# Regrouping the tail of the second mixture-of-experts layer into four portions, and which portions are pre-filled with pad rows

A Trainium2 kernel in raw Bass, reviewed for correctness before it was run.

## The reference

~~~python
import numpy as np
import jax
import jax.numpy as jnp
def _softmax(x, axis=-1):
    return jax.nn.softmax(x, axis=axis)
def _gelu(x):
    return jax.nn.gelu(x, approximate=True)
def _silu(x):
    return jax.nn.silu(x)
def _sigmoid(x):
    return jax.nn.sigmoid(x)
def _layernorm(x, axis=-1, eps=1e-05):
    m = jnp.mean(x, axis=axis, keepdims=True)
    v = jnp.var(x, axis=axis, keepdims=True)
    return (x - m) / jnp.sqrt(v + eps)
def _scatter_add(tgt, idx, src, axis=0):
    return tgt.at[idx].add(src)
def _segment_sum(src, seg, n):
    return jax.ops.segment_sum(src, seg, n)
kernel_name = 'mk_lm_tower_d2_tok_ids512_r4_522131'
def setup_inputs(seed: int=0):
    np.random.seed(seed)
    _w = jnp.asarray
    def _rec_inputs():
        import jax
        import jax.numpy as jnp
        _rk = jax.random.key(seed)
        x = jax.random.randint(jax.random.fold_in(_rk, 1), (64, 256), 0, 8000, jnp.int32)
        return x
    x = _rec_inputs()
    def _L0_tok_setup():
        import jax, jax.numpy as jnp
        import numpy as np
        VOCAB = 8000
        DIM = 128
        PAD_IDX = 0
        key = jax.random.key(seed)
        k_tok, k_w = jax.random.split(key)
        tensor = jax.random.randint(k_tok, (16, 512), 0, VOCAB, dtype=jnp.int64)
        weight = jax.random.normal(k_w, (VOCAB, DIM), dtype=jnp.float32)
        weight = weight.at[PAD_IDX].set(0.0)
        return {'tensor': tensor, 'weight': weight}
    _L0_tok_all = _L0_tok_setup()
    _L0_tok_in = {k: v for k, v in _L0_tok_all.items() if k in ('weight',)}
    del _L0_tok_all
    def _L0_attn_setup():
        import jax, jax.numpy as jnp
        import numpy as np
        DIM = 128
        HEADS = 8
        def _reference_tuple_inner(x, Wqkv, temperature, Wproj, bproj):
            B, N, C = x.shape
            H = temperature.shape[0]
            D = C // H
            qkv = (x @ Wqkv.T).reshape(B, N, 3, H, D).transpose(2, 0, 3, 1, 4)
            q, k, v = (qkv[0], qkv[1], qkv[2])
            q = jax.nn.relu(q)
            k = jax.nn.relu(k)
            ksum = k.sum(axis=2)
            denom = jnp.clip(jnp.einsum('bhnd,bhd->bhn', q, ksum), 100.0)[..., None]
            attn = jnp.einsum('bhnd,bhne->bhde', k, v) * temperature
            attn1 = jnp.einsum('bhnd,bhde->bhne', q, attn)
            out = attn1 / denom
            y = out.transpose(0, 2, 1, 3).reshape(B, N, C) @ Wproj.T + bproj
            return (y, attn1)
        key = jax.random.key(seed)
        k1, k2, k3, k4 = jax.random.split(key, 4)
        head_dim = DIM // HEADS
        scale = head_dim ** (-0.5)
        x = jax.random.normal(k1, (4, 1024, DIM), dtype=jnp.float32)
        Wqkv = jax.random.normal(k2, (3 * DIM, DIM), dtype=jnp.float32) * DIM ** (-0.5)
        temperature = jnp.ones((HEADS, 1, 1), dtype=jnp.float32) * scale
        Wproj = jax.random.normal(k3, (DIM, DIM), dtype=jnp.float32) * DIM ** (-0.5)
        bproj = jnp.zeros((DIM,), dtype=jnp.float32)
        return {'x': x, 'Wqkv': Wqkv, 'temperature': temperature, 'Wproj': Wproj, 'bproj': bproj}
    _L0_attn_all = _L0_attn_setup()
    _L0_attn_in = {k: v for k, v in _L0_attn_all.items() if k in ('Wqkv', 'temperature', 'Wproj', 'bproj')}
    del _L0_attn_all
    def _L0_ffn_setup():
        import jax, jax.numpy as jnp
        import numpy as np
        NUM_EXPERTS = 32
        GROUP_SIZE = 4
        NUM_GROUPS = NUM_EXPERTS // GROUP_SIZE
        C_CAP = 1.0
        key = jax.random.key(seed)
        ks = jax.random.split(key, 5)
        B, S, H = (16, 512, 128)
        D_FF = int(H * 4 * (2.0 / 3.0))
        x = jax.random.normal(ks[0], (B, S, H), dtype=jnp.float32)
        W_router = jax.random.normal(ks[1], (H, NUM_EXPERTS), dtype=jnp.float32) * (1.0 / np.sqrt(H))
        b_router = jnp.zeros((NUM_EXPERTS,), dtype=jnp.float32)
        W_up = jax.random.normal(ks[2], (NUM_GROUPS, H, D_FF), dtype=jnp.float32) * (1.0 / np.sqrt(H))
        b_up = jnp.zeros((NUM_GROUPS, D_FF), dtype=jnp.float32)
        W_down = jax.random.normal(ks[3], (NUM_EXPERTS, D_FF, H), dtype=jnp.float32) * (1.0 / np.sqrt(D_FF))
        b_down = jnp.zeros((NUM_EXPERTS, H), dtype=jnp.float32)
        return {'x': x, 'W_router': W_router, 'b_router': b_router, 'W_up': W_up, 'b_up': b_up, 'W_down': W_down, 'b_down': b_down}
    _L0_ffn_all = _L0_ffn_setup()
    _L0_ffn_in = {k: v for k, v in _L0_ffn_all.items() if k in ('W_router', 'b_router', 'W_up', 'b_up', 'W_down', 'b_down')}
    del _L0_ffn_all
    def _L1_attn_setup():
        import math
        import jax, jax.numpy as jnp
        import numpy as np
        key = jax.random.key(seed)
        ks = jax.random.split(key, 6)
        b, t, e, h = (4, 256, 128, 8)
        x = jax.random.normal(ks[0], (b, t, e), dtype=jnp.float32)
        s = 0.02
        Wq = jax.random.normal(ks[1], (e, e * h), dtype=jnp.float32) * s
        Wk = jax.random.normal(ks[2], (e, e * h), dtype=jnp.float32) * s
        Wv = jax.random.normal(ks[3], (e, e * h), dtype=jnp.float32) * s
        Wo = jax.random.normal(ks[4], (e * h, e), dtype=jnp.float32) * s
        bo = jnp.zeros((e,), dtype=jnp.float32)
        return {'x': x, 'Wq': Wq, 'Wk': Wk, 'Wv': Wv, 'Wo': Wo, 'bo': bo}
    _L1_attn_all = _L1_attn_setup()
    _L1_attn_in = {k: v for k, v in _L1_attn_all.items() if k in ('Wq', 'Wk', 'Wv', 'Wo', 'bo')}
    del _L1_attn_all
    def _L1_ffn_setup():
        import jax, jax.numpy as jnp
        import numpy as np
        B, S, H, E, K = (8, 1024, 128, 8, 2)
        key = jax.random.key(seed)
        ks = jax.random.split(key, 7)
        s_h = 1.0 / np.sqrt(H)
        s_2h = 1.0 / np.sqrt(2 * H)
        return {'x': jax.random.normal(ks[0], (B, S, H), dtype=jnp.float32), 'gate_w': jax.random.uniform(ks[1], (H, E), minval=-s_h, maxval=s_h, dtype=jnp.float32), 'gate_b': jax.random.uniform(ks[2], (E,), minval=-s_h, maxval=s_h, dtype=jnp.float32), 'w1': jax.random.uniform(ks[3], (E, H, 2 * H), minval=-s_h, maxval=s_h, dtype=jnp.float32), 'b1': jax.random.uniform(ks[4], (E, 2 * H), minval=-s_h, maxval=s_h, dtype=jnp.float32), 'w2': jax.random.uniform(ks[5], (E, 2 * H, H), minval=-s_2h, maxval=s_2h, dtype=jnp.float32), 'b2': jax.random.uniform(ks[6], (E, H), minval=-s_2h, maxval=s_2h, dtype=jnp.float32)}
    _L1_ffn_all = _L1_ffn_setup()
    _L1_ffn_in = {k: v for k, v in _L1_ffn_all.items() if k in ('gate_w', 'gate_b', 'w1', 'b1', 'w2', 'b2')}
    del _L1_ffn_all
    return {'x': x, 'L0_tok_weight': _L0_tok_in['weight'], 'L0_attn_Wqkv': _L0_attn_in['Wqkv'], 'L0_attn_temperature': _L0_attn_in['temperature'], 'L0_attn_Wproj': _L0_attn_in['Wproj'], 'L0_attn_bproj': _L0_attn_in['bproj'], 'L0_ffn_W_router': _L0_ffn_in['W_router'], 'L0_ffn_b_router': _L0_ffn_in['b_router'], 'L0_ffn_W_up': _L0_ffn_in['W_up'], 'L0_ffn_b_up': _L0_ffn_in['b_up'], 'L0_ffn_W_down': _L0_ffn_in['W_down'], 'L0_ffn_b_down': _L0_ffn_in['b_down'], 'L1_attn_Wq': _L1_attn_in['Wq'], 'L1_attn_Wk': _L1_attn_in['Wk'], 'L1_attn_Wv': _L1_attn_in['Wv'], 'L1_attn_Wo': _L1_attn_in['Wo'], 'L1_attn_bo': _L1_attn_in['bo'], 'L1_ffn_gate_w': _L1_ffn_in['gate_w'], 'L1_ffn_gate_b': _L1_ffn_in['gate_b'], 'L1_ffn_w1': _L1_ffn_in['w1'], 'L1_ffn_b1': _L1_ffn_in['b1'], 'L1_ffn_w2': _L1_ffn_in['w2'], 'L1_ffn_b2': _L1_ffn_in['b2']}
def reference(x, L0_tok_weight, L0_attn_Wqkv, L0_attn_temperature, L0_attn_Wproj, L0_attn_bproj, L0_ffn_W_router, L0_ffn_b_router, L0_ffn_W_up, L0_ffn_b_up, L0_ffn_W_down, L0_ffn_b_down, L1_attn_Wq, L1_attn_Wk, L1_attn_Wv, L1_attn_Wo, L1_attn_bo, L1_ffn_gate_w, L1_ffn_gate_b, L1_ffn_w1, L1_ffn_b1, L1_ffn_w2, L1_ffn_b2):
    import jax
    import jax.numpy as jnp
    def _L0_tok_ref(tensor, weight):
        import jax, jax.numpy as jnp
        import numpy as np
        VOCAB = 8000
        DIM = 128
        PAD_IDX = 0
        return jnp.take(weight, tensor, axis=0)
    def _L0_attn_ref(x, Wqkv, temperature, Wproj, bproj):
        import jax, jax.numpy as jnp
        import numpy as np
        DIM = 128
        HEADS = 8
        def _reference_tuple_inner(x, Wqkv, temperature, Wproj, bproj):
            B, N, C = x.shape
            H = temperature.shape[0]
            D = C // H
            qkv = (x @ Wqkv.T).reshape(B, N, 3, H, D).transpose(2, 0, 3, 1, 4)
            q, k, v = (qkv[0], qkv[1], qkv[2])
            q = jax.nn.relu(q)
            k = jax.nn.relu(k)
            ksum = k.sum(axis=2)
            denom = jnp.clip(jnp.einsum('bhnd,bhd->bhn', q, ksum), 100.0)[..., None]
            attn = jnp.einsum('bhnd,bhne->bhde', k, v) * temperature
            attn1 = jnp.einsum('bhnd,bhde->bhne', q, attn)
            out = attn1 / denom
            y = out.transpose(0, 2, 1, 3).reshape(B, N, C) @ Wproj.T + bproj
            return (y, attn1)
        return _reference_tuple_inner(x, Wqkv, temperature, Wproj, bproj)[0]
    def _L0_ffn_ref(x, W_router, b_router, W_up, b_up, W_down, b_down):
        import jax, jax.numpy as jnp
        import numpy as np
        NUM_EXPERTS = 32
        GROUP_SIZE = 4
        NUM_GROUPS = NUM_EXPERTS // GROUP_SIZE
        C_CAP = 1.0
        B, S, H = x.shape
        bs = B * S
        E = NUM_EXPERTS
        k = min(int(bs * C_CAP) // E, bs)
        xf = x.reshape(bs, H)
        h = xf @ W_router + b_router
        Sm = jax.nn.softmax(h, axis=-1)
        G_ek, idx_ek = jax.lax.top_k(Sm.T, k)
        tokens = xf[idx_ek]
        D_FF = W_up.shape[-1]
        tok_g = tokens.reshape(NUM_GROUPS, GROUP_SIZE, k, H)
        up = jnp.einsum('gjkh,ghf->gjkf', tok_g, W_up) + b_up[:, None, None, :]
        act = jax.nn.silu(up).reshape(E, k, D_FF)
        Eout = jnp.einsum('ekf,efh->ekh', act, W_down) + b_down[:, None, :]
        weighted = G_ek[..., None] * Eout
        y = jnp.zeros((bs, H), dtype=x.dtype).at[idx_ek.reshape(-1)].add(weighted.reshape(-1, H))
        return y.reshape(B, S, H)
    def _L1_attn_ref(x, Wq, Wk, Wv, Wo, bo):
        import math
        import jax, jax.numpy as jnp
        import numpy as np
        b, t, e = x.shape
        h = Wq.shape[1] // e
        q = (x @ Wq).reshape(b, t, h, e).transpose(0, 2, 1, 3)
        k = (x @ Wk).reshape(b, t, h, e).transpose(0, 2, 1, 3)
        v = (x @ Wv).reshape(b, t, h, e).transpose(0, 2, 1, 3)
        q = q / math.sqrt(e)
        dot = jnp.einsum('bhqe,bhke->bhqk', q, k)
        causal = jnp.tril(jnp.ones((t, t), dtype=bool))
        dot = jnp.where(causal[None, None], dot, -jnp.inf)
        att = jax.nn.softmax(dot, axis=-1)
        out = jnp.einsum('bhqk,bhke->bhqe', att, v)
        out = out.transpose(0, 2, 1, 3).reshape(b, t, h * e)
        return out @ Wo + bo
    def _L1_ffn_ref(x, gate_w, gate_b, w1, b1, w2, b2):
        import jax, jax.numpy as jnp
        import numpy as np
        B, S, H, E, K = (8, 1024, 128, 8, 2)
        logits = jnp.einsum('bsh,he->bse', x, gate_w) + gate_b
        topk_vals, topk_idx = jax.lax.top_k(logits, K)
        topk_weights = jax.nn.softmax(topk_vals, axis=-1)
        mask = jax.nn.one_hot(topk_idx, E, dtype=topk_weights.dtype)
        weights = jnp.einsum('bske,bsk->bse', mask, topk_weights)
        h = jax.nn.relu(jnp.einsum('bsh,ehf->bsef', x, w1) + b1)
        expert_out = jnp.einsum('bsef,efh->bseh', h, w2) + b2
        return jnp.einsum('bseh,bse->bsh', expert_out, weights)
    h = _L0_tok_ref(x, L0_tok_weight)
    h = h + _L0_attn_ref(_layernorm(h, axis=-1), L0_attn_Wqkv, L0_attn_temperature, L0_attn_Wproj, L0_attn_bproj)
    h = h + _L0_ffn_ref(_layernorm(h, axis=-1), L0_ffn_W_router, L0_ffn_b_router, L0_ffn_W_up, L0_ffn_b_up, L0_ffn_W_down, L0_ffn_b_down)
    h = h + _L1_attn_ref(_layernorm(h, axis=-1), L1_attn_Wq, L1_attn_Wk, L1_attn_Wv, L1_attn_Wo, L1_attn_bo)
    h = h + _L1_ffn_ref(_layernorm(h, axis=-1), L1_ffn_gate_w, L1_ffn_gate_b, L1_ffn_w1, L1_ffn_b1, L1_ffn_w2, L1_ffn_b2)
    return h
_drawn_inputs = setup_inputs
def setup_inputs(seed=0):
    import zlib
    import numpy as np
    out = dict(_drawn_inputs(seed))
    spreads = {'L0_attn_temperature': (0.25, 0.6),
     'L0_attn_bproj': (0.0, 0.1),
     'L0_ffn_b_router': (0.0, 0.364),
     'L0_ffn_b_up': (0.0, 0.416),
     'L0_ffn_b_down': (0.0, 0.311),
     'L1_attn_bo': (0.0, 0.1)}
    factors = {'L1_attn_Wq': 8.0, 'L1_attn_Wk': 8.0, 'L1_ffn_b1': 3.947}
    for name, (base, spread) in spreads.items():
        noise = np.random.default_rng([zlib.crc32(name.encode()), seed]).standard_normal(out[name].shape)
        drawn = base * np.exp(spread * noise) if base else spread * noise
        out[name] = jnp.asarray(drawn.astype(out[name].dtype))
    for name, factor in factors.items():
        out[name] = (out[name] * factor).astype(out[name].dtype)
    return out
~~~

## The kernel before

This version passed the check below.

Parts that the change does not touch are left out, as marked.

~~~python
from contextlib import ExitStack
import concourse.bass as bass
from concourse import mybir
F32 = mybir.dt.float32
F16 = mybir.dt.float16
F32R = mybir.dt.float32r
BF16 = mybir.dt.bfloat16
U32 = mybir.dt.uint32
U16 = mybir.dt.uint16
I32 = mybir.dt.int32
ALU = mybir.AluOpType
ACT = mybir.ActivationFunctionType
AX = mybir.AxisListType
P = 128
C = 128
NTOK = 64 * 256
NT = NTOK // P
TG = 4
NG = NT // TG
EPS = 1e-5
H0, D0 = 8, 16
E0 = 32
CAP = NTOK // E0
FF = 341
FCH = (128, 128, FF - 256)
ROW = C + E0
ROWA = ROW + C
NTAB = 3
H1 = 8
E1, F1 = 8, 256
BIG = 1e30
UT = P
PORTS = ((0, 14), (14, 22), (22, 27), (27, 30), (30, 31))
ND = PORTS[-1][1]
NKA = 3
NK = len(PORTS)
XR, WR, YR = 11, 8, 4
REGS = [(g1 - g0) * TG * P + UT for g0, g1 in PORTS]
AREAS = [E1 * (r + UT) for r in REGS]
BASES = [sum(AREAS[:k]) for k in range(NK)]
NUNS = [2 * TG * (g1 - g0) + E1 for g0, g1 in PORTS]
UNIT0 = [sum(NUNS[:k]) for k in range(NK + 1)]
WB = F1 + 2 * C + 2 + C
LAGS = ((0, 1, 2), (0, 1, 3))
END0, ER = UNIT0[NKA], 12
RING = END0 + WR
XW = C + 2
NOWHERE = 1 << 20
def portion(g):
    return [k for k, (g0, g1) in enumerate(PORTS) if g0 <= g < g1][0]
def place_steps():
    steps, at, ends, slot = [], {}, [], 0
    for k, (g0, g1) in enumerate(PORTS):
        lags = LAGS[k >= NKA]
        slot = max(slot, (g1 + 2) * 2 * H1)
        for r in range(NUNS[k] + lags[2]):
            at[slot + r] = len(steps)
            steps.append([UNIT0[k] + r - d if 0 <= r - d < NUNS[k] else None for d in lags])
        slot += NUNS[k] + lags[2]
        ends.append(slot)
    return steps, at, ends
def first(i):
    return isinstance(i, int) and i == 0
class Steps:
    def __init__(self, eng, sem, base=0):
        self.eng, self.sem, self.base, self.n = eng, sem, base, 0
    def done(self, ins):
        ins.then_inc(self.sem, 1)
        self.n += 1
    def wait(self):
        self.eng.wait_ge(self.sem, self.base + self.n)
def lm_tower(nc, x, L0_tok_weight, L0_attn_Wqkv, L0_attn_temperature, L0_attn_Wproj, L0_attn_bproj,
             L0_ffn_W_router, L0_ffn_b_router, L0_ffn_W_up, L0_ffn_b_up, L0_ffn_W_down, L0_ffn_b_down,
             L1_attn_Wq, L1_attn_Wk, L1_attn_Wv, L1_attn_Wo, L1_attn_bo,
             L1_ffn_gate_w, L1_ffn_gate_b, L1_ffn_w1, L1_ffn_b1, L1_ffn_w2, L1_ffn_b2, out):
    with ExitStack() as ctx:
        def sb(name, shape, dt=F32):
            return ctx.enter_context(nc.sbuf_tensor(name, shape, dt))
        def sem(name):
            return ctx.enter_context(nc.semaphore(name))
        bank = [ctx.enter_context(nc.psum_tensor(f"bank{n}", [P, 512], F32)) for n in range(8)]
        tables = [nc.dram_tensor(f"table{k}", (NTOK, ROWA), F32).ap() for k in range(NTAB)]
        h3buf = nc.dram_tensor("h3buf", (NTOK, C), F32).ap()
        sums_b = [t[:, ROW:ROWA].rearrange("(n j p) c -> n p j c", j=2, p=P) for t in tables]
        h3buf_g = h3buf.rearrange("(g j p) c -> g p j c", j=TG, p=P)
        out_g = out.rearrange("b (j p) c -> (b j) p c", p=P).rearrange("(g j) p c -> g p j c", j=TG)
        spread_rows = nc.dram_tensor("spread_rows", (sum(AREAS), XW), F32).ap()
        bundle = nc.dram_tensor("bundle", (E1, P, WB), F32).ap()
        zbuf = nc.dram_tensor("zbuf", (2 * NTOK, C), F32).ap()
        zbuf_g = zbuf.rearrange("(g j p k) c -> g p j (k c)", j=TG, p=P, k=2)
        h3buf_b = h3buf.rearrange("(n j p) c -> n p j c", j=2, p=P)
        tables_g = [t.rearrange("(g j p) c -> g p j c", j=TG, p=P) for t in tables]
        ident = sb("ident", [P, P])
        ones = sb("ones", [P, P])
        head = sb("head", [H0, P])
        headt = sb("headt", [H0, P])
        headc = sb("headc", [P, H0])
        mtemp = sb("mtemp", [P, P])
        temp = sb("temp", [H0, 1])
        junkf = sb("junkf", [P, CAP], I32)
        slotf = sb("slotf", [P, TG], I32)
        tilef = sb("tilef", [P, 1], I32)
        whichi = sb("whichi", [P, E1], I32)
        wqkv_n = sb("wqkv_n", [P, 3, C])
        wproj_n = sb("wproj_n", [P, C])
        wqkvT = sb("wqkvT", [P, 3 * C])
        wprojT = sb("wprojT", [P, C])
        bproj = sb("bproj", [P, C])
        wrout = sb("wrout", [P, E0])
        brout = sb("brout", [P, E0])
        idrow = sb("idrow", [P, P], I32)
        idrowf = sb("idrowf", [P, P])
        ids = sb("ids", [P, NT], U32)
        vo_place = sb("vo_place", [P, 4, 2 * TG * C])
        pr_place = sb("pr_place", [P, 3, 2 * TG * C])
        def group_view(place, k):
            return place[:, k].rearrange("p (q j c) -> p q j c", q=2, j=TG)
        idst = sb("idst", [P, 4, TG], U32)
        xg = vo_place[:, 0:2].rearrange("p k (q j c) -> p (k q) j c", q=2, j=TG)
        st = sb("st", [P, 4, TG, 6])
        mv = sb("mv", [P, 4, TG, 2])
        lnv = sb("lnv", [P, 4, TG])
        rs = sb("rs", [P, 4, TG])
        rt = sb("rt", [P, 4, TG])
        nm = sb("nm", [P, 4, TG])
        xn = group_view(vo_place, 2)
        xT = vo_place[:, 3].rearrange("p (q t) -> p q t", q=2)
        kk = group_view(pr_place, 0)
        vv = sb("vv", [P, 2, TG, C + 1])
        qT = sb("qT", [P, 2, TG * P])
        md = sb("md", [P, 2, 2, C + H0])
        den = sb("den", [P, 2, TG, H0])
        oo = group_view(pr_place, 1)
        oT = pr_place[:, 2].rearrange("p (q t) -> p q t", q=2)
        rows4 = sb("rows4", [P, 4, TG, ROWA])
        def h1_at(g):
            return rows4[:, g % 4, :, ROW:ROWA]
        def x2_at(g):
            return rows4[:, g % 4, :, 0:C]
        x2T = sb("x2T", [P, 2, TG * P])
        lg = sb("lg", [P, 2, TG, E0])
        mx = sb("mx", [P, 2, TG])
        sm = sb("sm", [P, 2, TG])
        bproj3 = sb("bproj3", [P, TG * C], BF16)
        brout3 = sb("brout3", [P, TG * E0], BF16)
        pa = sb("pa", [P, NT, E0])
        kb = sb("kb", [P, NG * P])
        lanes = sb("lanes", [P, P])
        before = sb("before", [P, P])
        slot16 = sb("slot16", [P, CAP], F16)
        slotc = sb("slotc", [P, TG])
        junk = sb("junk", [P, NG * P], BF16)
        half16 = vo_place[:, 0:2].rearrange("p k n -> p (k n)").bitcast(U16)
        thr = sb("thr", [P, 1])
        thrh = sb("thrh", [P, 1])
        thrw = sb("thrw", [P, 2], U32)
        cand = sb("cand", [P, 2])
        keep = sb("keep", [P, 1])
        need = sb("need", [P, 1])
        cnt = sb("cnt", [P, 1])
        cnta = sb("cnta", [P, 1])
        lanesh = mtemp
        lanes16 = sb("lanes16", [P, P], BF16)
        candc = sb("candc", [P, 1])
        quota = sb("quota", [P, 1])
        diag = sb("diag", [E0, 2, E0])
        tq = sb("tq", [P, 2, E0])
        pc = sb("pc", [P, E0, P])
        xg_more = pc[:, 0:4 * TG].rearrange("p (q j) c -> p q j c", q=4)
        w1d = rows4[:].rearrange("p k j c -> p (k j c)")[:, 2 * NTAB * 2 * C:2 * NTAB * 2 * C + E1 * F1].rearrange("p (x f) -> p x f", x=E1)
        w2d = [t[:].rearrange("p q n -> p (q n)").rearrange("p (x k m) -> p x (k m)", x=E1 // 2, k=2) for t in (qT, x2T)]
        def w2d_at(x, k):
            return w2d[x // 4][:, x % 4, k * C:(k + 1) * C]
        def down_at(c):
            return bank[7 if c % 2 else 4][:, (c // 2) * P:(c // 2 + 1) * P]
        def xg_at(g):
            return xg[:, g % 8] if g % 8 < 4 else xg_more[:, g % 8 - 4]
        def probs_of(g):
            return rows4[:, g % 4, :, C:ROW]
        sel = sb("sel", [P, 2, P])
        cum = sb("cum", [P, 2, P])
        base = sb("base", [P, 2])
        edge = sb("edge", [P, 2])
        tab = sb("tab", [P, P + 1], F16)
        from0 = sb("from0", [P, CAP], F16)
        oneh = sb("oneh", [P, CAP], F16)
        tbase = sb("tbase", [P, TG])
        cnt4 = sb("cnt4", [P, TG])
        idx = sb("idx", [P, 4, TG], U32)
        xeT = sb("xeT", [P, TG * P])
        wup = sb("wup", [P, 2, FF])
        bup_n = sb("bup_n", [8, FF])
        bupT = sb("bupT", [P, 3, 8])
        bupg = sb("bupg", [P, 3])
        wdn = sb("wdn", [P, 2, 3, C])
        ac = sb("ac", [P, 3, TG * P])
        gate = sb("gate", [P, 2, TG])
        vvf = vv[:].rearrange("p q j c -> p (q j c)")
        def hd_at(x, k):
            return vvf[:, k * TG * P:(k + 1) * TG * P] if x % 2 else ac[:, k]
        yd = xeT[:].rearrange("p (j c) -> p j c", j=TG)
        b2d = wup[0:E1].rearrange("p q f -> p (q f)")[:, 0:C]
        gTd = wdn[0:E1].rearrange("p q k c -> p (q k c)")[:, 0:TG * P]
# ... lines 204 to 247 left out
        mask = sb("mask", [P, TG, E1], BF16)
        row0 = sb("row0", [P, NK, E1], I32)
        desti = sb("desti", [P, 2, TG], I32)
        dest = sb("dest", [P, 2, TG])
        nextrow = sb("nextrow", [P, NK, E1])
        rk = sb("rk", [P, TG, E1])
        posm = sb("posm", [P, 2, TG, E1])
# ... lines 255 to 257 left out
        padrow = sb("padrow", [P, XW])
        ends = sb("ends", [1, NK, E1], U32)
        ui = sb("ui", [P, NK], I32)
        uf = sb("uf", [P, NK])
        row0f = sb("row0f", [P, NK, E1])
        nun = sb("nun", [P, E1])
        nuni = sb("nuni", [P, E1], U32)
# ... lines 265 to 267 left out
        ur = sb("ur", [P, 1])
        unit_x = sb("unit_x", [P, NK], U32)
        unit_r = sb("unit_r", [P, NK], U32)
        pcf = pc[:].rearrange("p e t -> p (e t)")
        b2s = pcf[:, 3072:4096].rearrange("p (x c) -> p x c", x=E1)
# ... lines 273 to 290 left out
        with ExitStack() as early:
            def sbe(name, shape):
                return early.enter_context(nc.sbuf_tensor(name, shape, F32))
# ... lines 294 to 313 left out
        kv_mm = sem("kv_mm")
        kv_ready = sem("kv_ready")
        q_mm = sem("q_mm")
        q_ready = sem("q_ready")
        kvs_mm = sem("kvs_mm")
        md_ready = sem("md_ready")
        o_mm = sem("o_mm")
        o_ready = sem("o_ready")
        oT_mm = sem("oT_mm")
        oT_ready = sem("oT_ready")
        y_mm = sem("y_mm")
        h1_ready = sem("h1_ready")
        x2_ready = sem("x2_ready")
        x2T_mm = sem("x2T_mm")
        x2T_ready = sem("x2T_ready")
        lg_mm = sem("lg_mm")
        lg_sub = sem("lg_sub")
        lg_exp = sem("lg_exp")
        p_ready = sem("p_ready")
        pa_ready = sem("pa_ready")
        pT_mm = sem("pT_mm")
        pT_ready = sem("pT_ready")
        stored_x = [sem(f"stored_x{p}") for p in range(2)]
        dve_step = sem("dve_step")
        lanes_s = sem("lanes_s")
        pcT_mm = sem("pcT_mm")
        pc_ready = sem("pc_ready")
        bup_mm = sem("bup_mm")
        bup_ready = sem("bup_ready")
        cnt_ready = sem("cnt_ready")
        cnt_act_ready = sem("cnt_act_ready")
        cand_ready = sem("cand_ready")
        cnt_mm = sem("cnt_mm")
        find_step = sem("find_step")
        diag_ready = sem("diag_ready")
        tq_mm = sem("tq_mm")
        tq_ready = sem("tq_ready")
        cum_ready = sem("cum_ready")
        base_mm = sem("base_mm")
        sel_step = sem("sel_step")
        oneh_ready = sem("oneh_ready")
        tab_mm = sem("tab_mm")
        idx_ready = sem("idx_ready")
        xe_in = [sem(f"xe_in{p}") for p in range(2)]
        xeT_mm = sem("xeT_mm")
        xeT_ready = sem("xeT_ready")
        wup_in = [sem(f"wup_in{p}") for p in range(2)]
        wdn_in = [sem(f"wdn_in{p}") for p in range(2)]
        up_mm = sem("up_mm")
        ac_ready = sem("ac_ready")
        dn_mm = sem("dn_mm")
        ye_ready = sem("ye_ready")
        written = [sem(f"written{b}") for b in range(NTAB)]
        w_c = sem("w_c")
        masks_begun = sem("masks_begun")
        mask_set = sem("mask_set")
        wT_mm = sem("wT_mm")
        wT_ready = sem("wT_ready")
        fold_mm = sem("fold_mm")
        fold_ready = sem("fold_ready")
        h2_in = [sem(f"h2_in{p}") for p in range(2)]
        h2_ready = sem("h2_ready")
        hb_ready = sem("hb_ready")
        prep_step = sem("prep_step")
        xn3_ready = sem("xn3_ready")
        xT3_mm = sem("xT3_mm")
        xT3_ready = sem("xT3_ready")
        part_ready = sem("part_ready")
        parts_split = sem("parts_split")
        g_mm = sem("g_mm")
        g_ready = sem("g_ready")
        vo_mm = sem("vo_mm")
        vo_ready = sem("vo_ready")
        s_mm = sem("s_mm")
        max_ready = sem("max_ready")
        exp_ready = sem("exp_ready")
        rinv_ready = sem("rinv_ready")
        pr_ready = sem("pr_ready")
        pr_ready_pool = sem("pr_ready_pool")
        prT_mm = sem("prT_mm")
        prT_ready = sem("prT_ready")
        head_mm = sem("head_mm")
        h3_ready = sem("h3_ready")
        h3_out = [sem(f"h3_out{p}") for p in range(2)]
        NB = NTOK // (2 * P)
        GBANK, VBANK, SBANK, OBANK = 0, 2, (3, 4), 1
        S_LAG, N_LAG, T_LAG, O_LAG = 1, 2, 4, 5
        PRN = 5
        POOL_NORM = (PORTS[0][1] + 2) * 2 * H1
        TWO_T = (PORTS[0][1] + 2) * 2 * H1 - 2 * T_LAG
        def t_bank(u):
            return bank[6] if u < TWO_T and u % 2 else bank[5]
        def there(u, count=NB * H1):
            return not isinstance(u, int) or 0 <= u < count
        consts4 = sem("consts4")
        dense_out = sem("dense_out")
        d_step = sem("d_step")
        xn4_ready = sem("xn4_ready")
        xT4_mm = sem("xT4_mm")
        xT4_ready = sem("xT4_ready")
        gate_mm = sem("gate_mm")
        lg4_ready = sem("lg4_ready")
        gap_ready = sem("gap_ready")
        gap_exp = sem("gap_exp")
        mask_ready = sem("mask_ready")
        rank_mm = sem("rank_mm")
        rank_read = sem("rank_read")
        twice = sem("twice")
        pos_ready = sem("pos_ready")
        spread = sem("spread")
        padded = sem("padded")
        table_step = sem("table_step")
        table_ready = sem("table_ready")
        xu_in = [sem(f"xu_in{q}") for q in range(WR)]
        end_in = xu_in + [sem(f"end_in{q}") for q in range(WR, ER)]
        def end_there(j):
            q = j % ER
            return 32 * (j // ER + 1 + (len(range(q, RING, WR)) if q < WR else 0))
        xy_mm = sem("xy_mm")
        xTu_ready = sem("xTu_ready")
        bundled = sem("bundled")
        yw_ready = sem("yw_ready")
        upu_mm = sem("upu_mm")
        hTu_ready = sem("hTu_ready")
        yu_ready = sem("yu_ready")
        z_out = [sem(f"z_out{q}") for q in range(YR)]
        z_in = [sem(f"z_in{p}") for p in range(2)]
        res_step = sem("res_step")
        res_ready = sem("res_ready")
        out_done = [sem(f"out_done{p}") for p in range(2)]
        BIAS_STEPS = 20
        NU = E0 // 4
        NP = NG // 2
        def portion_of(t):
            return [k for k in range(NK) if UNIT0[k] <= t < UNIT0[k + 1]][0]
        def gated(i):
            return 0 <= i < NG
        STEPS, STEP_AT, STEP_END = place_steps()
        U = NB * H1
        NI = -(-(STEP_END[-1] + 4) // (2 * H1))
        INSIDE = min(c for u, c in STEP_AT.items() if u >= U + H1)
        SLOT_OF = {STEPS[c][0]: u for u, c in STEP_AT.items() if STEPS[c][0] is not None}
        LOADS = {}
        for t, u in SLOT_OF.items():
            early = u - 4 if t < RING + WR else max(u - 4 - min(3, (t - RING - WR + 2) // 2), (PORTS[portion_of(t)][1] + 1) * 2 * H1 + H1 + 1)
            LOADS.setdefault(early, []).append(t)
        assert UNIT0[NKA] % WR == 0 and SLOT_OF[RING] >= U + H1
        PER_TABLE = 11
        def upto(c, d):
            return sum(st[d] is not None for st in STEPS[:max(c, 0)])
        def xy_bank(c):
            return bank[6] if c < INSIDE else bank[(6, 1)[(c - INSIDE) % 2]]
        def up_bank(c):
            return bank[7] if c < INSIDE else bank[(7, 5)[(c - INSIDE) % 2]]
        def free_at(c):
            return c if c <= INSIDE else c - 1
        def given(t, q):
            return 16 * len([v for v in range(t) if v % YR == q])
        HALF = NG * P // 2
        HIGH = 14
        ATOK = 1280
        DTOK = NG * P - ATOK
        PIECES = ((0, 640), (640, 2048), (2048, DTOK))
        LAST_PIECES = tuple((k * 1024, (k + 1) * 1024) for k in range(4))
        COUNTS = HIGH + 1 + 16 + 1
        RESULT_AT = {}
        for k, (g0, g1) in enumerate(PORTS[:-1]):
            for g in range(g0, g1):
                RESULT_AT[STEP_END[k] + ((6 + 4 * (g - g0)) if k < NKA - 1 else (8 + 5 * (g - g0)))] = g
        LATE = 10
        FILLED = NK - 2
        DENSE = (ND + 1) * 2 * H1 + 13
        UPS, DOWNS = 3 * E0, TG * E0
        DENSE_STEP = 3
        DENSE_END = DENSE + DENSE_STEP * (E1 - 1) + 1
        def dense(u, d):
            x, between = divmod(u - DENSE - d, DENSE_STEP)
            return x if 0 <= x < E1 and not between else None
        def dense_bank(x):
            return bank[GBANK if x % 2 else VBANK]
        assert list(RESULT_AT.values()) == list(range(PORTS[-1][0]))
        NI = max(NI, -(-(max(max(RESULT_AT) + LATE, DENSE_END + 7) + 1) // (2 * H1)))
        def rounds(eng, one):
            for w in range(2):
                one(0, w)
            for v in range(1, NP // 2 - 1):
                for w in range(2):
                    one(v, w)
            for w in range(2):
                one(NP // 2 - 1, w)
        def within(i):
            return not isinstance(i, int) or 0 <= i < NP
        block = ctx.enter_context(nc.Block())
        @block.sync
        def _(sp):
            sp.dma_start(idrow[:], x.rearrange("b (t p) -> (b t) p", p=P)).then_inc(x_in, 16)
            sp.dma_start(wqkv_n[:], L0_attn_Wqkv.rearrange("(k p) c -> p k c", p=P)).then_inc(w_in, 16)
            sp.dma_start(wproj_n[:], L0_attn_Wproj).then_inc(w_in, 16)
            sp.dma_start(bproj[:], L0_attn_bproj.partition_broadcast(P)).then_inc(w_in, 16)
            sp.dma_start(wrout[:], L0_ffn_W_router).then_inc(w_in, 16)
            sp.dma_start(brout[:], L0_ffn_b_router.partition_broadcast(P)).then_inc(w_in, 16)
            sp.dma_start(temp[:], L0_attn_temperature.rearrange("h a b -> h (a b)")).then_inc(w_in, 16)
            sp.dma_start(wqn[:], L1_attn_Wq).then_inc(w_c, 16)
            sp.dma_start(wkn[:], L1_attn_Wk).then_inc(w_c, 16)
            sp.dma_start(wvn[:], L1_attn_Wv).then_inc(w_c, 16)
            sp.dma_start(won[:], L1_attn_Wo.rearrange("(h e) m -> e h m", h=H1)).then_inc(w_c, 16)
            sp.dma_start(bo[:], L1_attn_bo.partition_broadcast(P)).then_inc(w_c, 16)
            sp.dma_start(gw[:], L1_ffn_gate_w).then_inc(w_c, 16)
            sp.dma_start(gb[:], L1_ffn_gate_b.partition_broadcast(P)).then_inc(w_c, 16)
            sp.dma_start(b1n[:], L1_ffn_b1).then_inc(w_c, 16)
            sp.dma_start(bup_n[:], L0_ffn_b_up).then_inc(w_c, 16)
            def store_rows(g, p):
                sp.wait_ge(p_ready, g + 1)
                for k in range(NTAB):
                    sp.dma_start(tables_g[k][bass.ds(g, 1)].rearrange("a p j c -> (a p) j c"), rows4[:, g % 4]).then_inc(stored_x[p], 16)
            def one(v, w):
                i = 2 * v + w
                if within(i - 1):
                    for p in range(2):
                        store_rows(2 * (i - 1) + p, p)
            rounds(sp, one)
            for p in range(2):
                store_rows(NG - 2 + p, p)
            for p in range(2):
                sp.wait_ge(stored_x[p], 16 * NTAB * NP)
            def load_up(u, p):
                sp.dma_start(wup[:, p], L0_ffn_W_up[bass.ds(u, 1)].rearrange("a h f -> (a h) f")).then_inc(wup_in[p], 16)
            def load_down(e, p):
                w = L0_ffn_W_down[bass.ds(e, 1)].rearrange("a f h -> (a f) h")
                sp.dma_start(wdn[:, p, 0:2], w[0:2 * P].rearrange("(k p) h -> p k h", p=P)).then_inc(wdn_in[p], 16)
                sp.dma_start(wdn[0:FCH[2], p, 2], w[2 * P:FF]).then_inc(wdn_in[p], 16)
                sp.dma_start(wdn[FCH[2]:FCH[2] + 1, p, 2], L0_ffn_b_down[bass.ds(e, 1)]).then_inc(wdn_in[p], 16)
            for e in range(2):
                load_up(0, e)
                load_down(e, e)
            sp.wait_ge(w_c, 16 * 9)
            sp.wait_ge(consts4, 10 + 3 * NK)
            for k in range(FILLED, NK):
                sp.dma_start(spread_rows[BASES[k]:BASES[k] + AREAS[k]].rearrange("(j p) c -> p j c", p=P),
                             padrow[:].unsqueeze(1).to_broadcast([P, AREAS[k] // P, XW])).then_inc(w_c, 16)
            def reload(v, last):
                for q in range(2 if last else 4):
                    e, p = 4 * v + q, q % 2
                    sp.wait_ge(dn_mm, TG * (e + 1))
                    load_up(v + q // 2, p)
                    load_down(e + 2, p)
            for v in range(0, NU - 1):
                reload(v, False)
            reload(NU - 1, True)
            def load_h2(n, p):
                for k in range(NTAB):
                    sp.dma_start(hparts[:, p, k], sums_b[k][bass.ds(n, 1)].rearrange("a p j c -> (a p) j c")).then_inc(h2_in[p], 16)
            for b in range(NTAB):
                sp.wait_ge(written[b], 64 * len(range(b, E0, NTAB)))
            for p in range(2):
                load_h2(p, p)
            sp.dma_start(w1s, L1_ffn_w1.rearrange("x h f -> h x f")).then_inc(w_c, 16)
            sp.dma_start(w2s.rearrange("p x (k m) -> p x k m", k=2), L1_ffn_w2.rearrange("x (k p) m -> p x k m", p=P)).then_inc(w_c, 16)
            sp.dma_start(b2s, L1_ffn_b2.partition_broadcast(P)).then_inc(w_c, 16)
            sp.wait_ge(consts4, 10 + 3 * NK)
            for k in range(FILLED):
                sp.dma_start(spread_rows[BASES[k] + E1 * REGS[k]:BASES[k] + AREAS[k]].rearrange("(j p) c -> p j c", p=P),
                             padrow[:].unsqueeze(1).to_broadcast([P, E1, XW])).then_inc(w_c, 16)
            def make_bundle():
                sp.wait_ge(w_c, 16 * (12 + NK))
                sp.wait_ge(xeT_ready, 1)
                place = bundle.rearrange("x p c -> p x c")
                sp.dma_start(place[:, :, 0:F1], w1s).then_inc(bundled, 16)
                sp.dma_start(place[:, :, F1:F1 + 2 * C], w2s).then_inc(bundled, 16)
                sp.dma_start(place[:, :, F1 + 2 * C:F1 + 2 * C + 2], b1T[:]).then_inc(bundled, 16)
                sp.dma_start(place[:, :, F1 + 2 * C + 2:WB], b2s).then_inc(bundled, 16)
            def load_dense():
                sp.dma_start(w1d, L1_ffn_w1.rearrange("x h f -> h x f")).then_inc(w_c, 16)
                for q in range(2):
                    sp.dma_start(w2d[q].rearrange("p x (k m) -> p x k m", k=2),
                                 L1_ffn_w2[4 * q:4 * q + 4].rearrange("x (k p) m -> p x k m", p=P)).then_inc(w_c, 16)
                sp.dma_start(b2d, L1_ffn_b2).then_inc(w_c, 16)
            def store_dense():
                sp.wait_ge(ye_ready, DOWNS + E1 + 1)
                sp.dma_start(out_g[ND:ND + 1].rearrange("a p j c -> (a p) j c"), yd).then_inc(dense_out, 16)
            def portion_there(k):
                sp.wait_ge(bundled, 64)
                sp.wait_ge(spread, 128 * PORTS[k][1])
                sp.wait_ge(table_ready, k + 1)
            def pad_regions(k):
                g1 = PORTS[k][1]
                sp.wait_ge(table_step, PER_TABLE * k + 1)
                for e in range(E1):
                    end = sp.value_load(ends[0:1, k, e:e + 1], min_val=0, max_val=BASES[k] + E1 * REGS[k] - UT)
                    sp.dma_start(spread_rows[bass.ds(end, UT)], padrow[:]).then_inc(padded, 16)
                sp.wait_ge(bundled, 64)
                sp.wait_ge(padded, 16 * E1 * (k + 1))
                sp.wait_ge(spread, 128 * g1)
                sp.wait_ge(table_ready, k + 1)
            def load_unit(t):
                k = portion_of(t)
                j = t - UNIT0[k]
                if t >= WR:
                    sp.wait_ge(yu_ready, t - WR + 1)
                if t >= XR:
                    sp.wait_ge(z_out[(t - XR) % YR], given(t - XR + 1, (t - XR) % YR))
                r = sp.value_load(unit_r[j:j + 1, k:k + 1], min_val=0, max_val=BASES[k] + AREAS[k] - UT)
                sp.dma_start(xu_at(t), spread_rows[bass.ds(r, UT)]).then_inc(xu_in[t % WR], 16)
                e = sp.value_load(unit_x[j:j + 1, k:k + 1], min_val=0, max_val=E1 - 1)
                sp.dma_start(wu_at(t), bundle[bass.ds(e, 1)].rearrange("a p c -> (a p) c")).then_inc(xu_in[t % WR], 16)
            def load_end(t):
                k, q = portion_of(t), t - RING
                j = t - UNIT0[k]
                if q == 0:
                    sp.wait_ge(head_mm, U)
                if q >= ER:
                    sp.wait_ge(z_out[(t - ER) % YR], given(t - ER + 1, (t - ER) % YR))
                r = sp.value_load(unit_r[j:j + 1, k:k + 1], min_val=0, max_val=BASES[k] + AREAS[k] - UT)
                sp.dma_start(xu_at(t), spread_rows[bass.ds(r, UT)]).then_inc(end_in[q % ER], 16)
                if q % 2 == 0:
                    if q < WR:
                        sp.wait_ge(yu_ready, t - WR + 1)
                    e = sp.value_load(unit_x[j:j + 1, k:k + 1], min_val=0, max_val=E1 - 1)
                    sp.dma_start(wu_at(t), bundle[bass.ds(e, 1)].rearrange("a p c -> (a p) c")).then_inc(end_in[q % ER], 16)
            def turn_result(c):
                if c >= 2:
                    sp.wait_ge(res_ready, c - 1)
                    sp.dma_start(out_g[bass.ds(c - 2, 1)].rearrange("a p j c -> (a p) j c"), res[:, c % 2]).then_inc(out_done[c % 2], 16)
                if c < ND:
                    k = portion(c)
                    if c == PORTS[k][0]:
                        for q in range(YR):
                            sp.wait_ge(z_out[q], given(UNIT0[k + 1], q))
                        for q in range(2):
                            sp.wait_ge(h3_out[q], 16 * PORTS[k][1])
                    sp.dma_start(zx[:, c % 2], zbuf_g[bass.ds(c, 1)].rearrange("a p j c -> (a p) j c")).then_inc(z_in[c % 2], 16)
                    sp.dma_start(h3x[:, c % 2], h3buf_g[bass.ds(c, 1)].rearrange("a p j c -> (a p) j c")).then_inc(z_in[c % 2], 16)
            def double(g):
                sp.wait_ge(xn4_ready, g + 1)
                sp.dma_start(xr4s[g % 2][:, 1, :, 0:C], xr4s[g % 2][:, 0, :, 0:C]).then_inc(twice, 16)
            def store_h(n):
                sp.wait_ge(h3_ready, n + 1)
                sp.dma_start(h3buf_b[bass.ds(n, 1)].rearrange("a p j c -> (a p) j c"), h3[:, n % 2]).then_inc(h3_out[n % 2], 16)
            for u in range(NI * 2 * H1):
                n, h = u // H1, u % H1
                i, p = n // 2, n % 2
# ... lines 655 to 668 left out
                if u == DENSE_END + 7:
                    store_dense()
                for k in range(FILLED):
                    if (i, p, h) == (PORTS[k][1] + 1, 1, 4):
                        pad_regions(k)
                for t in LOADS.get(u, ()):
                    if t in UNIT0[FILLED:NK]:
                        portion_there(portion_of(t))
                    (load_unit if t < RING else load_end)(t)
                if u in RESULT_AT:
                    turn_result(RESULT_AT[u])
            for c in range(PORTS[NK - 1][0], ND + 2):
                turn_result(c)
            for p in range(2):
# ... lines 683 to 685 left out
        def _(pool):
# ... lines 687 to 738 left out
            pool.memset(padrow[:, C + 1:XW].bitcast(U32), NOWHERE).then_inc(consts4, 1)
            for k in range(NK):
                pool.iota(row0[:, k], pattern=[[REGS[k], E1]], base=BASES[k], channel_multiplier=0).then_inc(consts4, 1)
                pool.iota(ui[:, k:k + 1], pattern=[[0, 1]], base=BASES[k], channel_multiplier=UT).then_inc(consts4, 1)
            pool.wait_ge(consts4, 4 + 2 * NK)
            pool.tensor_copy(which[:], whichi[:]).then_inc(consts4, 1)
            for k in range(NK):
                pool.tensor_copy(nextrow[:, k], row0[:, k]).then_inc(consts4, 1)
            pool.tensor_copy(row0f[:], row0[:]).then_inc(consts4, 1)
# ... lines 748 to 752 left out
            pool.tensor_copy(identb[:], ident[:]).then_inc(consts4, 1)
            pool.wait_ge(consts4, 12 + 3 * NK)
            for k in (0, 2):
                pool.affine_select(out=causal[:, k * P:(k + 1) * P], in_=causal[:, k * P:(k + 1) * P], compare_op=ALU.is_ge,
# ... lines 757 to 860 left out
            for q in range(YR):
                pool.wait_ge(z_out[q], given(UNIT0[NK], q))
        @block.scalar
        def _(act):
# ... lines 865 to 1085 left out
        def _(dve):
# ... lines 1087 to 1120 left out
            ROOT = 12
# ... lines 1122 to 1170 left out
            LN_STEPS = 2 * (TG + 1)
            BEFORE = 2 * LN_STEPS + ROOT
# ... lines 1173 to 1364 left out
            PER = 12
# ... lines 1366 to 1388 left out
            PREP = 2 + 1 + ROOT
# ... lines 1390 to 1438 left out
            gate_steps = {"per": 0}
            dve.wait_ge(consts4, 10 + 3 * NK)
            dve.wait_ge(w_c, 16 * 9)
            def gate_stats(g):
# ... lines 1443 to 1572 left out
            TABLE_PARTS = 7
# ... lines 1574 to 1619 left out
            def slots(i):
                for p in range(2):
                    n = 2 * i + p
                    for h in range(H1):
# ... lines 1624 to 1673 left out
                        if u - 1 in STEP_AT:
                            unit_out(STEP_AT[u - 1])
                        for k in range(NK):
                            if i == PORTS[k][1] + 1 and p == 0 and h < TABLE_PARTS:
                                table(k, h)
                        if u - LATE in RESULT_AT and u - LATE >= U:
                            results(RESULT_AT[u - LATE])
            split(0, 0)
            GATE_SLOTS = {(0, 5): gate_stats, (0, 7): gate_norm, (1, 4): gate_top,
# ... lines 1683 to 1690 left out
            for i in range(NI):
                slots(i)
            for c in range(PORTS[NK - 1][0], ND):
                results(c)
        @block.tensor
        def _(pe):
# ... lines 1697 to 1724 left out
            def one(v, w):
# ... lines 1726 to 1766 left out
                for p in range(2):
# ... lines 1768 to 1771 left out
                    if first(i) and p == 0:
                        pe.wait_ge(bias_step, BIAS_STEPS)
                        pe.wait_ge(consts4, 11 + 3 * NK)
                    pe.matmul(bank[4 * p + 2][:, :], onesb[:], bproj3[:], start=True, stop=False, skip_group_check=True)
                if within(i - 1):
# ... lines 1777 to 1903 left out
            pe.wait_ge(idx_ready, E0)
            pe.wait_ge(consts4, 14 + 3 * NK)
            PARTS = ((1, 0), (0, 1), (0, 0))
            def turned(n):
# ... lines 1908 to 2029 left out
            def dense_up(x):
                if x == 0:
                    pe.wait_ge(xT4_ready, NG)
                    pe.wait_ge(w_c, 16 * (16 + NK))
                    pe.wait_ge(exp_ready, U)
                else:
# ... lines 2036 to 2088 left out
_INS = ['x', 'L0_tok_weight', 'L0_attn_Wqkv', 'L0_attn_temperature', 'L0_attn_Wproj', 'L0_attn_bproj',
# ... lines 2090 to 2092 left out
def kernel(**inputs):
# ... lines 2094 to 2099 left out
    for name in _INS:
        a = _np.ascontiguousarray(inputs[name])
        arrays[f"in_{name}_dram"] = a
        args.append(nc.dram_tensor(f"in_{name}_dram", a.shape, _mybir.dt.from_np(a.dtype), kind="ExternalInput").ap())
    args.append(nc.dram_tensor("out_0_dram", (64, 256, C), F32, kind="ExternalOutput").ap())
# ... lines 2105 to 2108 left out
~~~

## The change

The sparse expert layer processes token groups in portions, each with its own spread area, unit table and run of 128-row units. The change joins the last two portions, groups 27 to 29 and group 30, into one portion of four groups. This saves eight rounding units, one table and one pipeline drain. `FILLED` moves with `NK`, so that the first three portions still get explicit end padding and only the last area is pre-filled as a whole.

~~~diff
--- before.py
+++ after.py
@@ -29,9 +29,9 @@
 H1 = 8
 E1, F1 = 8, 256
 BIG = 1e30
 UT = P
-PORTS = ((0, 14), (14, 22), (22, 27), (27, 30), (30, 31))
+PORTS = ((0, 14), (14, 22), (22, 27), (27, 31))
 ND = PORTS[-1][1]
 NKA = 3
 NK = len(PORTS)
 XR, WR, YR = 11, 8, 4
@@ -480,9 +480,9 @@
         for k, (g0, g1) in enumerate(PORTS[:-1]):
             for g in range(g0, g1):
                 RESULT_AT[STEP_END[k] + ((6 + 4 * (g - g0)) if k < NKA - 1 else (8 + 5 * (g - g0)))] = g
         LATE = 10
-        FILLED = NK - 2
+        FILLED = NK - 1
         DENSE = (ND + 1) * 2 * H1 + 13
         UPS, DOWNS = 3 * E0, TG * E0
         DENSE_STEP = 3
         DENSE_END = DENSE + DENSE_STEP * (E1 - 1) + 1
~~~

## The check

The check is the build for the chip, then a run in the instruction-level simulator with its race detector on. The run must end, and the outputs must be finite and agree with the reference within bounds. The ways it can end:

A. it passes
B. a data race: two accesses to the same memory (SBUF, PSUM or DRAM) that nothing orders, a PSUM bank conflict among them
C. a semaphore race: a wait that different increments can meet, or an increment or clear that is not ordered with a wait and can change what the wait sees
D. deadlock or hang: instructions wait on each other for ever, whether the build finds the cycle, the simulator stops, or the run times out
E. NaN or inf turns up in an output or on the way
F. wrong values: finite, but they differ from the reference by more than the check allows
G. a read of memory that was never written or still holds another tile's data, or an access out of bounds
H. the build refuses the kernel: no space, an operand or instruction that the hardware rules do not allow, or a check of the builder such as low-precision accumulation
I. the chip stops the program with an error

## The review, before the run

**Derived sizes.** `REGS` becomes 7296, 4224, 2688, 2176 and `AREAS` 59392, 34816, 22528, 18432. `NUNS` is 120, 72, 48, 40 and `UNIT0` is 0, 120, 192, 240, 280. An expert can receive at most 2048 rows from four groups, which fits 2176. Needed units lie between 32 and 40, so at most eight are idle, and the `E1*UT` tail of the area covers them. All row numbers stay below 2^24, and `unit_r[j:j+1, k:k+1]` reaches at most partition 119.

**Slots.** `place_steps` puts portion 2 at 464..513 and portion 3 at 528..570; previously portion 3 started at 514. The asserts hold: `UNIT0[NKA] % WR` is 240 % 8 = 0, `SLOT_OF[RING]` is 536 >= 520, and `RESULT_AT` covers groups 0..26. `NI` falls from 37 to 36, which is 576 slots. The last `unit_out` is at 571, the last in-loop result at 552 and `store_dense` at 554, so nothing shown is cut off.

**Pad fill and uninitialised reads.** With `FILLED` = 3, `pad_regions` still serves portions 0..2, and the early loop fills all of portion 3. `w_c` counts 9 loads, 1 fill, 3 weight loads and 3 tail fills. That is 16 = 12+NK, matching `make_bundle`. Four dense loads then give 16+NK, matching `dense_up`. The `consts4` waits are written in `NK` and scale.

**Portion handover.** `UNIT0[FILLED:NK]` is [240], so `portion_there(3)` runs at slot 524. It waits for `spread` 128*31 and `table_ready` 4. `table(3, h)` runs at slots 512..518. Slot 524 is 16*(g1+1)+12, the same relative slot at which `pad_regions` makes these waits for the other portions.

**PSUM.** `INSIDE` moves from step 252 to 246, the first step of portion 3. Step 246 transposes into bank 6, and `free_at(246)` = 246 demands that everything earlier is drained. Step 247 is the first on banks 1 and 5, at slot 529, eight slots later than before. Step 248 returns to banks 6 and 7 with `free_at` = 247, which covers step 246. Step 246 has no up matmul, so a guard tied to that stage at `INSIDE` would be skipped. But `up_bank(246)` is still bank 7, so the guard for bank 5 belongs at 247, where unit 240 is present.

**Rings.** Units 248..279 use the end ring, j = 0..31; the old version reached j = 39. `load_end` for t >= 260 waits on `z_out` of t-12 about seven slots ahead of use, the same distance as before. `LOADS` stays in rising order.

**Results.** `turn_result(22)` at 522 waits for all 240 earlier units, which end at 513. Groups 27..30 now go through the trailing loops on both engines. The `c % 2` buffers stay guarded by `res_ready >= c - 1`, and group 27 first waits for `given(280, q)`.

**Least trusted places.** The first is the end-ring weight loads. For t = 249, 251, 253 and 255 the SP code loads no weights, so another queue, not shown, must load them. If it waits for `yu_ready` as SP does, those waits fall at slots 533..539, in the middle of the dense expert work. Previously they fell at 519..525, almost wholly before it. If that queue also evacuates dense results in the same slot, a cycle is conceivable. Each visible wait looks back to an earlier slot, or to a step that needs nothing SP issues later.

The second is the single fill DMA, now 128 x 144 = 18432 rows of 520 bytes where the largest was 14336. Spread over 16 engines this is 1152 descriptors each, far below the 65,535 limit that the Trainium skill's DMA page gives for the SP queue. A stricter builder limit is the remaining risk.

Numerics do not change: the same tokens meet the same experts with the same weights.

A 68%, B 6%, C 2%, D 9%, E 1%, F 3%, G 2%, H 8%, I 1%.

Forecast: A.

## The result

The version failed with a semaphore race.

~~~text
SemaphoreRace: SP (I-8722) increments semaphore 227:xu_in0 from 992 to 1008 and is not ordered after PE (I-56616)'s wait for it >= 992, which can be met by SP (I-8479) (incremented it to 976), SP (I-8493) (incremented it to 992) and also by SP (I-8493) (incremented it to 992) and this update: on hardware the wait may pass after either.
~~~

## The repair

A later version passed the same check. Against the failing version:

~~~diff
--- before.py
+++ after.py
@@ -615,18 +615,20 @@
                 r = sp.value_load(unit_r[j:j + 1, k:k + 1], min_val=0, max_val=BASES[k] + AREAS[k] - UT)
                 sp.dma_start(xu_at(t), spread_rows[bass.ds(r, UT)]).then_inc(xu_in[t % WR], 16)
                 e = sp.value_load(unit_x[j:j + 1, k:k + 1], min_val=0, max_val=E1 - 1)
                 sp.dma_start(wu_at(t), bundle[bass.ds(e, 1)].rearrange("a p c -> (a p) c")).then_inc(xu_in[t % WR], 16)
             def load_end(t):
                 k, q = portion_of(t), t - RING
                 j = t - UNIT0[k]
                 if q == 0:
                     sp.wait_ge(head_mm, U)
+                if q < WR:
+                    sp.wait_ge(xTu_ready, t - WR + 1)
                 if q >= ER:
                     sp.wait_ge(z_out[(t - ER) % YR], given(t - ER + 1, (t - ER) % YR))
                 r = sp.value_load(unit_r[j:j + 1, k:k + 1], min_val=0, max_val=BASES[k] + AREAS[k] - UT)
                 sp.dma_start(xu_at(t), spread_rows[bass.ds(r, UT)]).then_inc(end_in[q % ER], 16)
                 if q % 2 == 0:
                     if q < WR:
                         sp.wait_ge(yu_ready, t - WR + 1)
                     e = sp.value_load(unit_x[j:j + 1, k:k + 1], min_val=0, max_val=E1 - 1)
                     sp.dma_start(wu_at(t), bundle[bass.ds(e, 1)].rearrange("a p c -> (a p) c")).then_inc(end_in[q % ER], 16)
~~~

## Why

**The arithmetic of the message.** Each expert unit `t` below `RING` adds 32 to `xu_in[t % WR]`: 16 for its rows and 16 for its weights. On `xu_in0` unit 232 ends at 960. Unit 240, the first of the last portion, raises it to 976 and then 992. PE's wait for `>= 992` is therefore the wait for unit 240.

The next user of that semaphore is unit 248. `RING` is 248, so it goes through `load_end` with `q == 0`. The line `end_in = xu_in + [...]` makes `end_in[0]` the same semaphore. Its row DMA is the update from 992 to 1008.

**What ordered it before.** `load_unit` waits for `yu_ready, t - WR + 1` ahead of its first increment. `load_end` makes that wait only ahead of the weights, after the row DMA has been issued. For unit 248 the row DMA has one guard of its own, `sp.wait_ge(head_mm, U)`. That wait tells that attention has ended, not that PE has reached unit 240.

In the passing version portion 3 was `(27, 30)`. It began at slot max(514, 32\*16 = 512) = 514. `U` is 512 and `O_LAG` is 5, so the last head falls at about slot 516. PE had passed its wait for unit 240 two slots earlier, and `head_mm` supplied the missing order by accident of the schedule.

With `(27, 31)` the start is max(514, 33\*16 = 528) = 528, and unit 248's load stands at slot 532 of SP's program. Now `head_mm` reaches 512 some twelve slots before PE's wait for unit 240. The unit waits SP is shown to have made by then reach no further than unit 239, whose last stage is at slot 513; one of them is `yu_ready` at 240, from unit 247. Nothing shown orders the row DMA after PE's wait. Slot numbers in SP's code do not hold it back, so it can be in flight with unit 240's own loads.

**The repair.** `sp.wait_ge(xTu_ready, t - WR + 1)` stands before the row DMA for `q < WR`. For unit 248 it demands 241, which by its name and count means that unit 240's transposed rows are ready. PE must have waited for those rows to transpose them, so the increment now follows the wait. The later version passed the same check, which fits PE making its `xu_in` wait at that first stage. This is a real ordering edge, not a way round the checker. `PORTS` and `FILLED` keep their changed values, so the merge of portions did not need to be undone.

By the counts only `q == 0` needs the new wait. For `q` from 1 to 7, the latest earlier `yu_ready` wait in `load_end` speaks of unit `t - 9` or `t - 10`. The lag of 3 places that output after the first stage of unit `t - 8`. Restricting the wait to `q == 0` was not run.

**What stays open.** The PE loop and part of SP's slot loop are among the lines left out. The place of PE's wait within a slot, the last head at slot 516, and `head_mm` as the order that held before are read from the code shown, its constants and the two passing runs.

## On a chip

It can do harm on a chip: the Trainium skill's page "DMA: Bandwidth & Descriptors" says that when two DMAs in flight share a semaphore, the later one's early engine completions can fill the count before the earlier one has fully landed. Here unit 248's row DMA could let PE start unit 240 while some of that unit's loads are still in flight, giving stale operands and no error. That rests on the skill page and the code; no chip run is shown.

## The review in hindsight

The review worked out the decisive numbers itself: portion 3 moved from 514 to 528, and `SLOT_OF[RING]` is 536. It did not put them to the semaphore. The gap is under **Rings**: "`load_end` for t >= 260 waits on `z_out` of t-12 about seven slots ahead of use, the same distance as before." That checks only `q >= ER` and leaves out units 248 to 255, the first end-ring units to reuse `xu_in[0..7]`.

The later sentence "Each visible wait looks back to an earlier slot" asks about deadlock, not whether an increment is held behind the previous wait.

The visible code was enough for suspicion. `end_in = xu_in + ...` shares the semaphores, `load_end` puts `yu_ready` after the row DMA, and `q == 0` has only `head_mm`. With `U` = 512 and `O_LAG` = 5, that guard completes near slot 516, ahead of unit 240's new slot 528. C was given 2%.

## What to carry to other kernels

When a schedule shifts, list every semaphore that is reused and find, for each increment that can be in flight with those the consumer's previous wait counts, the wait that proves the consumer has passed that wait. A guard on an unrelated event, such as the end of an earlier phase, may supply that order only because of the old slot numbers. Separate data buffers do not help while the loads share a semaphore, and a guard placed after the first of two DMAs does not cover that first increment.
